# A change to a kernel

A Trainium2 kernel in raw Bass. Each change is traced through the code before it is run; then its result is given, and at the end why.

## The inputs

The reference program's inputs, by name, type and shape:

~~~text
L0_attn_hidden_states: float32 [4, 512, 256]
L0_attn_norm1_w: float32 [256]
L0_attn_in_proj_w: float32 [256, 1288]
L0_attn_conv_w: float32 [768, 4]
L0_attn_conv_b: float32 [768]
L0_attn_dt_bias: float32 [8]
L0_attn_A_log: float32 [8]
L0_attn_D_param: float32 [8]
L0_attn_mixer_norm_w: float32 [512]
L0_attn_out_proj_w: float32 [512, 256]
L0_attn_norm2_w: float32 [256]
L0_attn_gate_w: float32 [256, 704]
L0_attn_up_w: float32 [256, 704]
L0_attn_down_w: float32 [704, 256]
L0_ffn_gate_w: float32 [256, 8]
L0_ffn_w1: float32 [8, 256, 896]
L0_ffn_w2: float32 [8, 896, 256]
L0_ffn_w3: float32 [8, 256, 896]
~~~

## The kernel

This version passes the check below. Parts that the changes do not touch are left out, as marked.

~~~python
from contextlib import ExitStack
import numpy as np
import concourse.bass as bass
from concourse import mybir
P = 128
SEQS, SEQ = 4, 512
TOKENS = SEQS * SEQ
CH = SEQ // P
D = 256
KD = D // P
INNER = 512
HEADS, HD = 8, 64
STATE = 128
CONV = INNER + 2 * STATE
CB = CONV // P
TAPS = 4
PROJ = 2 * INNER + 2 * STATE + HEADS
INTER = 704
JB = -(-INTER // P)
REST = INTER - (JB - 1) * P
assert 2 * REST == P
E, TOP = 8, 2
M = 896
MB = M // P
HALF = M // 2
TILES = TOKENS * TOP // P + E - 1
LIST = TOKENS // P
SLOT_TILES = E * LIST + TILES - E - LIST + 1
EXPERT = 2 * KD * M + MB * D
EARLY = 2
LN_EPS, RMS_EPS = 1e-5, 1e-6
SERIES = 8
F32 = mybir.dt.float32
I32 = mybir.dt.int32
ALU = mybir.AluOpType
ACT = mybir.ActivationFunctionType
AX = mybir.AxisListType.X
C_ID, C_UPTO, C_AFTER, C_BEFORE, C_ONES = 0, P, 2 * P, 3 * P, 4 * P
C_RANK = 5 * P
C_LISTS = C_RANK + E
C_FULL = C_LISTS + E
C_TILE = C_FULL + LIST
C_ROW = C_TILE + TILES
C_TOKEN = C_ROW + 1
C_POW = C_TOKEN + SEQS * CH
N_CONST = C_POW + 4
V_N1, V_MN, V_N2 = 0, KD, KD + 4
V_CW = V_N2 + KD
V_CB = V_CW + CB * TAPS
V_DTB = V_CB + CB
V_ALOG = V_DTB + HEADS
V_D = V_ALOG + HEADS
N_VEC = V_D + HEADS
def constants():
    c = np.zeros((P, N_CONST), np.float32)
    r = np.arange(P)
    c[:, C_ID:C_ID + P] = np.eye(P)
    c[:, C_UPTO:C_UPTO + P] = r[:, None] <= r[None, :]
    c[:, C_AFTER:C_AFTER + P] = r[:, None] > r[None, :]
    c[:, C_BEFORE:C_BEFORE + P] = r[:, None] < r[None, :]
    c[:, C_ONES:C_ONES + P] = 1.0
# ... lines 62 to 71 left out
class Steps:
    def __init__(self, eng, sem, length):
        self.eng, self.sem, self.length = eng, sem, length
    def start(self, n):
        self.n, self.k = n, 0
    def then(self, ins):
        self.k += 1
        assert self.k <= self.length
        ins.then_inc(self.sem, 1)
        self.eng.wait_ge(self.sem, self.n * self.length + self.k)
    def end(self):
        assert self.k == self.length, (self.k, self.length)
def nth(n, per, k):
    return n * per + (k + 1)
def build(nc, hidden, vecs, consts, empty, in_proj, out_proj, gate_w, up_w, down_w,
          router_w, w1, w2, w3, out):
    xn_rows = nc.dram_tensor("xn_rows", [TOKENS + P, D], F32).ap()
    lists = nc.dram_tensor("lists", [SLOT_TILES * P, 2], F32).ap()
    ctx = ExitStack()
    with ctx:
        def sem(name):
            return ctx.enter_context(nc.semaphore(name))
        COLS = 53200
        big = ctx.enter_context(nc.sbuf_tensor("big", [P, COLS], F32))
        at = [EARLY * EXPERT]
        def cols(*shape):
            n = int(np.prod(shape))
            a = at[0]
            at[0] += n
            assert at[0] <= COLS, at[0]
            v = big[:, a:a + n]
            if len(shape) == 2:
                v = v.rearrange("p (a b) -> p a b", b=shape[1])
            if len(shape) == 3:
                v = v.rearrange("p (a b c) -> p a b c", b=shape[1], c=shape[2])
            return v
# ... lines 108 to 126 left out
        SOON = at[0] // EXPERT
# ... lines 128 to 138 left out
        junk_h = cols(D)
        dec = cols(3, CH, HEADS)
        dtx, dta, dtu, dtd, dtr, dts, dts2, dtq, dtp, dtl, dtv, dA = (cols(CH, HEADS) for _ in range(12))
        st6 = cols(CH, 6)
        mv = cols(CH, 2)
        ve, rs, rr, t4a, t4b, cur_rs, ssy, ry, vy, ssh, rh, vh, ve2, rs2 = (cols(CH) for _ in range(14))
        cur_mv = cols(CH, 2)
        st6b = cols(CH, 6)
        mv2 = cols(CH, 2)
        late_end = at[0]
        at[0] = E * EXPERT
        moe_small = at[0]
        xg = cols(KD * P)
        xT = cols(KD, P)
        sa = cols(2, HALF)
        ha = cols(MB, P)
        hTs = cols(MB, P)
        ys = cols(D)
        at[0] = max(at[0], late_end)
        cst = cols(N_CONST)
        vec = cols(N_VEC)
        wr = cols(KD, E)
        aneg = cols(HEADS)
        zero = cols(D)
        lg, rd, re_, rp, req, rsc, o1, o2, rq, sel, rpos, radr, rt = (cols(CH, E) for _ in range(13))
        rmx, rsum, rrec, rm1, rm2, p1, p2, ps12, pr12 = (cols(CH) for _ in range(9))
        rec = cols(CH, TOP, 2)
        slotf = cols(CH, TOP)
        slot = cols(CH, TOP).bitcast(I32)
        run = cols(E)
        full = cols(E, LIST)
# ... lines 170 to 172 left out
        gn = cols(E)
        ecol = cols(1)
        scol = cols(1)
        rcol = cols(1)
        ridx = cols(1).bitcast(I32)
        ge_row = cols(TILES, E)
        erowf = cols(TILES)
        erow = cols(TILES).bitcast(I32)
        recg = cols(2 * P)
        rec0 = cols(2)
        ids = cols(TILES).bitcast(I32)
        wts = cols(TILES)
        gidx = cols(1).bitcast(I32)
        sidx = cols(1).bitcast(I32)
        ident = cst[:, C_ID:C_ID + P]
        tri_upto = cst[:, C_UPTO:C_UPTO + P]
        tri_after = cst[:, C_AFTER:C_AFTER + P]
        tri_before = cst[:, C_BEFORE:C_BEFORE + P]
        ones = cst[:, C_ONES:C_ONES + P]
        def expert_cols(e, off, n):
            return big[:, bass.ds(e * EXPERT + off, n)]
        ps = ctx.enter_context(nc.psum_tensor("ps", [P, 8 * 512], F32))
        def bank(k, n=1):
            return ps[:, k * 512:(k + n) * 512]
        small_in, win_in, wout_in, wout_scaled, rest_in, x_first, x_rest = map(sem, ("small_in", "win_in", "wout_in", "wout_scaled", "rest_in", "x_first", "x_rest"))
        early_in, expert_in, lists_in, zeroed, pads_out = map(sem, ("early_in", "expert_in", "lists_in", "zeroed", "pads_out"))
        aneg_exp, aneg_ready, run_zero = map(sem, ("aneg_exp", "aneg_ready", "run_zero"))
        ln1_var, ln1_r, h_ready, hT_ps, hT0_taken, hT1_taken = map(sem, ("ln1_var", "ln1_r", "h_ready", "hT_ps", "hT0_taken", "hT1_taken"))
        cur_kept = sem("cur_kept")
        dt_ps, dt_taken, dt_abs, dt_exp, dA_ready, dec_ps, dec_taken = map(sem, ("dt_ps", "dt_taken", "dt_abs", "dt_exp", "dA_ready", "dec_ps", "dec_taken"))
        xbc_ps, tap_done, conv_taken, xc_ready = map(sem, ("xbc_ps", "tap_done", "conv_taken", "xc_ready"))
        z_ps, z_taken = map(sem, ("z_ps", "z_taken"))
        xs_ps, xs_taken, bg_ps, bg_taken, seg_ps, seg_taken = map(sem, ("xs_ps", "xs_taken", "bg_ps", "bg_taken", "seg_ps", "seg_taken"))
        mda_ready, xdt_ready, xdtd_ready, xsd_ready, em_ready = map(sem, ("mda_ready", "xdt_ready", "xdtd_ready", "xsd_ready", "em_ready"))
        off_ps, off_scaled, y_ps, y_taken, s_ps, s_taken, y3_ready, y4_ready, ssy_ready, ry_ready = map(sem, ("off_ps", "off_scaled", "y_ps", "y_taken", "s_ps", "s_taken", "y3_ready", "y4_ready", "ssy_ready", "ry_ready"))
        yT_ps, yT_taken, o_ps, o_taken, xh_ready, ssh_ready, rh_ready = map(sem, ("yT_ps", "yT_taken", "o_ps", "o_taken", "xh_ready", "ssh_ready", "rh_ready"))
        h2_ready, h2T_ps, h2T0_taken, h2T1_taken = map(sem, ("h2_ready", "h2T_ps", "h2T0_taken", "h2T1_taken"))
        gate_ps, gate_taken, up_ps, up_taken, down_ps, down_taken = map(sem, ("gate_ps", "gate_taken", "up_ps", "up_taken", "down_ps", "down_taken"))
        ln2_var, ln2_r, xn_ready, xn_out, x1_out = map(sem, ("ln2_var", "ln2_r", "xn_ready", "xn_out", "x1_out"))
        xnT_ps, xnT_taken, lg_ps, lg_taken = map(sem, ("xnT_ps", "xnT_taken", "lg_ps", "lg_taken"))
        route_d, route_e, sel_ready, pos_ps, pos_taken, rec_ready, rec_out = map(sem, ("route_d", "route_e", "sel_ready", "pos_ps", "pos_taken", "rec_ready", "rec_out"))
        ridx_ready, erow_ready, recg_in, rec0_in, recT_ps, ids_ready = map(sem, ("ridx_ready", "erow_ready", "recg_in", "rec0_in", "recT_ps", "ids_ready"))
        gidx_ready, sidx_ready, xg_in, xT_ps, xT_taken = map(sem, ("gidx_ready", "sidx_ready", "xg_in", "xT_ps", "xT_taken"))
        a_ps, a_taken, b_ps, b_taken, eT_ps, eT0_taken, eT1_taken, yd_ps, yd_taken, y_added = map(sem, ("a_ps", "a_taken", "b_ps", "b_taken", "eT_ps", "eT0_taken", "eT1_taken", "yd_ps", "yd_taken", "y_added"))
        ln1_step, dt_step, conv_step, gm_step, s_step, a_step, ln2_step, route_step, half_step, table_step = map(sem, ("ln1_step", "dt_step", "conv_step", "gm_step", "s_step", "a_step", "ln2_step", "route_step", "half_step", "table_step"))
        pool_ln1, pool_ry, pool_rh = map(sem, ("pool_ln1", "pool_ry", "pool_rh"))
        ALL = slice(0, CH)
        HALVES = ((SEQS - 1, slice(0, CH // 2)), (SEQS, slice(CH // 2, CH)))
        def over_seqs(eng, body):
            body(0, False, True)
            with eng.Fori(1, SEQS - 1) as b:
                body(b, True, True)
            body(SEQS - 1, True, False)
        block = ctx.enter_context(nc.Block())
        @block.sync
        def _(sp):
            xv = hidden.rearrange("(t p) d -> p t d", p=P)
            sp.dma_start(x[:, 0:CH, :], xv[:, 0:CH, :]).then_inc(x_first, 16)
            sp.dma_start(cst, consts).then_inc(small_in, 16)
            sp.dma_start(vec, vecs).then_inc(small_in, 16)
            sp.dma_start(win, in_proj.rearrange("(k p) n -> p k n", p=P)).then_inc(win_in, 16)
            sp.dma_start(wout, out_proj.rearrange("(k p) n -> p k n", p=P)).then_inc(wout_in, 16)
            sp.dma_start(x[:, CH:, :], xv[:, CH:, :]).then_inc(x_rest, 16)
            for w, full_part, half_part in ((gate_w, wgate, 0), (up_w, wup, REST)):
                w = w.rearrange("(k p) n -> p k n", p=P)
                sp.dma_start(full_part, w[:, :, 0:INTER - REST]).then_inc(rest_in, 16)
                sp.dma_start(wlast[:, :, half_part:half_part + REST], w[:, :, INTER - REST:INTER]).then_inc(rest_in, 16)
            sp.dma_start(wdown[:, 0:JB - 1, :], down_w[0:(JB - 1) * P, :].rearrange("(k p) n -> p k n", p=P)).then_inc(rest_in, 16)
            sp.dma_start(wdown[P - REST:P, JB - 1, :], down_w[(JB - 1) * P:INTER, :]).then_inc(rest_in, 16)
            sp.dma_start(wr, router_w.rearrange("(k p) n -> p k n", p=P)).then_inc(rest_in, 16)
            sp.dma_start(lists, empty).then_inc(lists_in, 16)
            sp.wait_ge(zeroed, 1)
            sp.dma_start(xn_rows[TOKENS:, :], zero).then_inc(pads_out, 16)
            sp.dma_start(out[TOKENS:, :], zero).then_inc(pads_out, 16)
            def load_expert(e, done):
                a = e * EXPERT
                for w, off in ((w1, 0), (w3, KD * M)):
                    sp.dma_start(big[:, a + off:a + off + KD * M].rearrange("p (k n) -> p k n", k=KD),
                                 w[e].rearrange("(k p) n -> p k n", p=P)).then_inc(done, 16)
                sp.dma_start(big[:, a + 2 * KD * M:a + EXPERT].rearrange("p (k n) -> p k n", k=MB),
                             w2[e].rearrange("(k p) n -> p k n", p=P)).then_inc(done, 16)
            def load_next(e):
                if e > EARLY:
                    sp.wait_ge(expert_in, 48 * (e - EARLY))
                load_expert(e, expert_in)
            for e in range(EARLY):
                load_expert(e, early_in)
            x1_rows = out[0:TOKENS, :].rearrange("(t p) d -> p t d", p=P)
            xn_tiles = xn_rows[0:TOKENS, :].rearrange("(t p) d -> p t d", p=P)
            def body(b, prev, nxt):
                sp.wait_ge(down_taken, nth(b, CH, CH - 1))
                sp.dma_start(x1_rows[:, bass.ds(b * CH, CH), :], x[:, bass.ds(b * CH, CH), :]).then_inc(x1_out, 16)
                sp.wait_ge(xn_ready, nth(b, 1, 0) if nxt else SEQS + 1)
                sp.dma_start(xn_tiles[:, bass.ds(b * CH, CH), :], xn).then_inc(xn_out, 16)
            body(0, False, True)
            with sp.Fori(1, SEQS - 1) as b:
                body(b, True, True)
            sp.wait_ge(o_taken, SEQS * CH)
            sp.wait_ge(ssy_ready, SEQS * CH)
            for e in range(EARLY, SOON):
                load_next(e)
            body(SEQS - 1, True, False)
            sp.wait_ge(x1_out, 16 * SEQS)
            sp.wait_ge(xn_out, 16 * SEQS)
            sp.wait_ge(lg_ps, SEQS + 1)
            sp.wait_ge(rec_out, 16 * CH * TOP * SEQS)
            sp.dma_start(rec0, lists[0:P, :]).then_inc(rec0_in, 16)
            sp.wait_ge(xg_in, 16 * 2)
            for e in range(SOON, E):
                load_next(e)
            sp.wait_ge(pads_out, 32)
            sp.wait_ge(lists_in, 16)
        @block.tensor
        def _(pe):
            mm = nc.tensor.matmul
            def transposed(out_ap, in_ap, n=P):
                return nc.tensor.transpose(out_ap, in_ap, ident[0:n, 0:n])
            def hT_(n):
                pe.wait_ge(h_ready, nth(n, 1, 0))
                for k in range(KD):
                    for t in range(CH):
                        last = transposed(bank(2 + k)[:, t * P:(t + 1) * P], h[:, t, k * P:(k + 1) * P])
                    last.then_inc(hT_ps, 1)
            def dt_(n):
                pe.wait_ge(hT0_taken, nth(n, 1, 0))
                pe.wait_ge(hT1_taken, nth(n, 1, 0))
                for t in range(CH):
                    for k in range(KD):
                        last = mm(bank(1)[:, t * HEADS:(t + 1) * HEADS], hT[:, k, t * P:(t + 1) * P],
                                  win[:, k, PROJ - HEADS:PROJ], start=(k == 0), stop=(k == KD - 1))
                last.then_inc(dt_ps, 1)
            def dec_(n):
                pe.wait_ge(dA_ready, nth(n, 1, 0))
                for i, tri in enumerate((tri_after, tri_upto, ones)):
                    last = mm(bank(1)[:, i * CH * HEADS:(i + 1) * CH * HEADS], tri,
                              dA.rearrange("p a b -> p (a b)"), start=True, stop=True)
                last.then_inc(dec_ps, 1)
            def xbc_(n, j):
                if j >= 2:
                    pe.wait_ge(conv_taken, nth(n, CB, j - 2))
                for k in range(KD):
                    last = mm(bank(4 + j % 2), win[:, k, INNER + j * P:INNER + (j + 1) * P], hT[:, k, :],
                              start=(k == 0), stop=(k == KD - 1))
                last.then_inc(xbc_ps, 1)
            def z_(b, t):
                if t >= 2:
                    pe.wait_ge(z_taken, nth(b, CH, t - 2))
                elif t == 1:
                    pe.wait_ge(dec_taken, nth(b, 1, 0))
                for k in range(KD):
                    last = mm(bank(t % 2), hT[:, k, t * P:(t + 1) * P], win[:, k, 0:INNER],
                              start=(k == 0), stop=(k == KD - 1))
                last.then_inc(z_ps, 1)
            def front(b, c, prev):
# ... lines 327 to 339 left out
                transposed(bank(3)[:, 0:P], xc[:, 4, l])
                mm(bank(3)[:, P:2 * P], xc[:, 4, l], xc[:, 5, l], start=True, stop=True).then_inc(bg_ps, 1)
            def seg_(b, c, prev):
                pe.wait_ge(mda_ready, nth(b, CH, c))
                if c > 0:
                    pe.wait_ge(seg_taken, nth(b, CH, c - 1))
                elif prev:
                    pe.wait_ge(down_taken, b * CH)
                for i in range(2):
                    last = mm(bank(4 + i), tri_after, mda[:, c % 2, i * 512:(i + 1) * 512], start=True, stop=True)
                last.then_inc(seg_ps, 1)
            def back(b, c, prev):
# ... lines 352 to 356 left out
                else:
                    pe.wait_ge(y_taken, nth(b, CH, c - 1))
                    pe.wait_ge(s_taken, nth(b, CH - 1, c - 1))
                    mm(bank(7), xc[:, 5, l], st, start=True, stop=True).then_inc(off_ps, 1)
                pe.wait_ge(em_ready, nth(b, CH, c))
                pe.wait_ge(xdt_ready, nth(b, CH, c))
# ... lines 363 to 366 left out
                if c < CH - 1:
                    pe.wait_ge(xdtd_ready, nth(b, CH - 1, c))
                    if c == 0 and not prev:
                        pe.wait_ge(z_taken, CH)
                    mm(bank(1), bg[:, c % 2, 0:P], xdtd[:, c % 2, :], start=True, stop=True).then_inc(s_ps, 1)
            def yT_(b, c):
                pe.wait_ge(y4_ready, nth(b, CH, c))
                if c > 0:
                    pe.wait_ge(o_taken, nth(b, CH, c - 1))
                for j in range(4):
                    last = transposed(bank(0)[:, j * P:(j + 1) * P], yb[:, c % 2, j * P:(j + 1) * P])
                last.then_inc(yT_ps, 1)
            def out_(b, c):
                pe.wait_ge(yT_taken, nth(b, CH, c))
                if isinstance(b, int) and b == 0 and c == 0:
                    pe.wait_ge(wout_scaled, 1)
                for k in range(4):
                    last = mm(bank(0)[:, 0:D], yTs[:, k, :], wout[:, k, :], start=(k == 0), stop=(k == 3))
                last.then_inc(o_ps, 1)
            def xnT_(n, t, b):
                if t == 0:
                    pe.wait_ge(xn_ready, nth(n, 1, 0))
                if t < CH - 1:
                    pe.wait_ge(xs_taken, nth(b, CH, t + 1))
                for k in range(KD):
                    last = transposed(bank(2)[:, k * P:(k + 1) * P], xn[:, t, k * P:(k + 1) * P])
                last.then_inc(xnT_ps, 1)
            def logits(n, t, b):
                pe.wait_ge(xnT_taken, nth(n, CH, t))
                pe.wait_ge(bg_taken, nth(b, CH, min(t + 1, CH - 1)))
                for k in range(KD):
                    last = mm(bank(3)[:, D + t * E:D + (t + 1) * E], xnT[:, k, :], wr[:, k, :], start=(k == 0), stop=(k == KD - 1))
                if t == CH - 1:
                    last.then_inc(lg_ps, 1)
            def positions(n, ts=ALL):
                pe.wait_ge(sel_ready, nth(n, 1, 0))
                s = sel[:, ts, :].rearrange("p a b -> p (a b)")
                to = slice(ts.start * E, ts.stop * E)
                mm(bank(6)[:, to], tri_before, s, start=True, stop=True)
                mm(bank(6)[:, CH * E:][:, to], ones, s, start=True, stop=True).then_inc(pos_ps, 1)
            def turn_half(part):
                n, ts = HALVES[part]
                pe.wait_ge(xn_ready, n + 1)
                if part == 1:
                    pe.wait_ge(xnT_taken, (SEQS - 1) * CH + 1)
                for k in range(KD):
                    for t in range(ts.start, ts.stop):
                        last = transposed(bank(2 + k)[:, t * P:(t + 1) * P], xn[:, t, k * P:(k + 1) * P])
                last.then_inc(xnT_ps, 1)
            def half_logits(part):
                n, ts = HALVES[part]
                pe.wait_ge(xnT_taken, (SEQS - 1) * CH + 1 + part)
                for t in range(ts.start, ts.stop):
                    for k in range(KD):
                        last = mm(bank(part)[:, t * E:(t + 1) * E], h2T[:, k, t * P:(t + 1) * P], wr[:, k, :],
                                  start=(k == 0), stop=(k == KD - 1))
                last.then_inc(lg_ps, 1)
# ... lines 424 to 473 left out
            def body(b, prev, nxt):
# ... lines 475 to 530 left out
                for j in range(JB):
                    mlp_up(b, j, nxt)
                    if prev and j == 3:
                        positions(b - 1)
                if nxt:
# ... lines 536 to 545 left out
            half_logits(1)
            for n, ts in HALVES:
                pe.wait_ge(pos_taken, n)
                positions(n, ts)
            pe.wait_ge(recg_in, 16)
            for i in range(2):
                last = transposed(bank(7)[:, i * TILES:(i + 1) * TILES],
                                  recg[0:TILES, :].rearrange("t (s two) -> t two s", two=2)[:, i, :], TILES)
            last.then_inc(recT_ps, 1)
            pe.wait_ge(erow_ready, 1)
            pe.wait_ge(ids_ready, 1)
            pe.wait_ge(early_in, 48 * EARLY)
            def xT_(i):
                pe.wait_ge(xg_in, 16 * (i + 1))
                for k in range(KD):
                    last = transposed(bank(6)[:, k * P:(k + 1) * P], xg[:, k * P:(k + 1) * P])
                last.then_inc(xT_ps, 1)
            def up(e, off, bk, done):
                for k in range(KD):
                    for n in range(2):
                        last = mm(bank(bk + n)[:, 0:HALF], xT[:, k, :], expert_cols(e, off + k * M + n * HALF, HALF),
                                  start=(k == 0), stop=(k == KD - 1))
                last.then_inc(done, 1)
            def hT_turn(i):
                pe.wait_ge(b_taken, i + 1)
                for j in range(MB):
                    last = transposed(bank(4, 2)[:, j * P:(j + 1) * P], ha[:, j, :])
                last.then_inc(eT_ps, 1)
            def down(i, first=False):
                e = pe.value_load(erow[0:1, bass.ds(i, 1)], min_val=0, max_val=E - 1)
                pe.wait_ge(eT0_taken, i + 1)
                pe.wait_ge(eT1_taken, i + 1)
                if not first:
                    pe.wait_ge(yd_taken, i)
                for j in range(MB):
                    last = mm(bank(7)[:, 0:D], hTs[:, j, :], expert_cols(e, 2 * KD * M + j * D, D),
                              start=(j == 0), stop=(j == MB - 1))
                last.then_inc(yd_ps, 1)
            def tile(i, prev, nxt, second=False):
                e = pe.value_load(erow[0:1, bass.ds(i, 1)], min_val=0, max_val=E - 1)
                pe.wait_ge(xT_taken, i + 1)
                if prev:
                    pe.wait_ge(a_taken, i)
                up(e, 0, 0, a_ps)
                if prev:
                    hT_turn(i - 1)
                up(e, KD * M, 2, b_ps)
                if nxt:
                    xT_(i + 1)
                if prev:
                    down(i - 1, second)
            xT_(0)
            tile(0, False, True)
            tile(1, True, True, True)
            with pe.Fori(EARLY, E) as i:
                pe.wait_ge(expert_in, 48 * (i - (EARLY - 1)))
                tile(i, True, True)
            with pe.Fori(E, TILES - 1) as i:
                tile(i, True, True)
            tile(TILES - 1, True, False)
            hT_turn(TILES - 1)
            down(TILES - 1)
        @block.scalar
        def _(act):
            A = nc.scalar.activation
            act.wait_ge(small_in, 32)
            A(aneg, vec[:, V_ALOG:V_ALOG + HEADS], ACT.Exp).then_inc(aneg_exp, 1)
            def hT0(n):
                act.wait_ge(hT_ps, nth(n, 2, 0))
                A(hT[:, 0, :], bank(2), ACT.Copy, scale=vec[:, V_N1:V_N1 + 1]).then_inc(hT0_taken, 1)
            def dt_e(n):
                act.wait_ge(dt_abs, nth(n, 1, 0))
                A(dtu, dta, ACT.Exp, scale=-1.0).then_inc(dt_exp, 1)
            def dec_e(n):
                act.wait_ge(dec_ps, nth(n, 1, 0))
                A(dec.rearrange("p a b c -> p (a b c)"), bank(1)[:, 0:3 * CH * HEADS], ACT.Exp).then_inc(dec_taken, 1)
            def tap(n, j):
                act.wait_ge(xbc_ps, nth(n, CB, j))
                w = V_CW + j * TAPS + TAPS - 1
                A(xc[:, j, :], bank(4 + j % 2), ACT.Identity, scale=vec[:, w:w + 1],
                  bias=vec[:, V_CB + j:V_CB + j + 1]).then_inc(tap_done, 1)
            def conv_silu(n, j):
                act.wait_ge(conv_taken, nth(n, CB, j))
                A(xc[:, j, :], xc[:, j, :], ACT.Silu).then_inc(xc_ready, 1)
            def decay(b, c):
                act.wait_ge(seg_ps, nth(b, CH, c))
                A(em[:, c % 2, :], bank(4, 2), ACT.Exp).then_inc(seg_taken, 1)
            def front(b, c):
                act.wait_ge(xs_ps, nth(b, CH, c))
                if not (isinstance(b, int) and b == 0 and c == 0):
                    act.wait_ge(xdt_ready, b * CH + c)
                    act.wait_ge(xsd_ready, b * CH + c)
                A(xs, bank(2), ACT.Copy).then_inc(xs_taken, 1)
                act.wait_ge(bg_ps, nth(b, CH, c))
                A(bg[:, c % 2, :], bank(3)[:, 0:2 * P], ACT.Copy).then_inc(bg_taken, 1)
            def x_D(b, c):
                act.wait_ge(xs_taken, nth(b, CH, c))
                if not (isinstance(b, int) and b == 0 and c < 2):
                    act.wait_ge(y_taken, b * CH + c - 1)
                for hh in range(HEADS):
                    q = slice(hh * HD, (hh + 1) * HD)
                    last = A(xsd[:, c % 2, q], xs[:, q], ACT.Copy, scale=vec[:, V_D + hh:V_D + hh + 1])
                last.then_inc(xsd_ready, 1)
            def z_silu(b, t):
                act.wait_ge(z_ps, nth(b, CH, t))
                A(sz[:, t, :], bank(t % 2), ACT.Silu).then_inc(z_taken, 1)
            def yT_copy(b, c):
                act.wait_ge(yT_ps, nth(b, CH, c))
                A(yTs.rearrange("p a b -> p (a b)"), bank(0), ACT.Copy).then_inc(yT_taken, 1)
            def xnT_copy(n, t):
                act.wait_ge(xnT_ps, nth(n, CH, t))
                A(xnT.rearrange("p k n -> p (k n)"), bank(2)[:, 0:D], ACT.Copy).then_inc(xnT_taken, 1)
            def logits_copy(n):
                act.wait_ge(lg_ps, nth(n, 1, 0))
                A(lg.rearrange("p a b -> p (a b)"), bank(3)[:, D:D + CH * E], ACT.Copy).then_inc(lg_taken, 1)
            def square_y(b, c):
                act.wait_ge(y4_ready, nth(b, CH, c))
                A(junk_y, yb[:, c % 2, :], ACT.Square, accum_out=ssy[:, c:c + 1]).then_inc(ssy_ready, 1)
            def square_h(b, c):
                act.wait_ge(o_taken, nth(b, CH, c))
                if not (isinstance(b, int) and b == 0 and c == 0):
                    act.wait_ge(ssh_ready, b * CH + c)
                A(junk_h, h1[:, c, :], ACT.Square, accum_out=ssh[:, c:c + 1]).then_inc(ssh_ready, 1)
            def route_exp(n):
                act.wait_ge(route_d, nth(n, 1, 0))
                A(re_, rd, ACT.Exp).then_inc(route_e, 1)
# ... lines 672 to 749 left out
            def xT_copy(i):
                act.wait_ge(xT_ps, i + 1)
                A(xT.rearrange("p k n -> p (k n)"), bank(6)[:, 0:D], ACT.Copy).then_inc(xT_taken, 1)
            def turn_tail(i):
                act.wait_ge(eT_ps, i + 1)
                A(hTs[:, 4:MB, :].rearrange("p a b -> p (a b)"), bank(5)[:, 0:(MB - 4) * P], ACT.Copy).then_inc(eT1_taken, 1)
            def tile(i, prev, nxt):
                act.wait_ge(a_ps, i + 1)
                if prev:
                    act.wait_ge(b_taken, i)
                A(sa, bank(0, 2).rearrange("p (a b) -> p a b", a=2)[:, :, 0:HALF], ACT.Silu).then_inc(a_taken, 1)
                if prev:
                    turn_tail(i - 1)
                if nxt:
                    xT_copy(i + 1)
# ... lines 765 to 771 left out
        def _(v):
            V = nc.vector
            idle = cols(8)
            def pass_wait(k):
                V.memset(idle[:, k:k + 1], 0.0)
            ln1 = Steps(v, ln1_step, 2)
# ... lines 778 to 782 left out
            def ln1_stats(n):
# ... lines 784 to 788 left out
                ln1.then(last)
                pass_wait(0)
                for t in range(CH):
                    last = V.bn_aggr(mv[:, t, :], st6[:, t, :])
# ... lines 793 to 795 left out
            def ln1_h(n):
                v.wait_ge(ln1_r, nth(n, 1, 0))
                for t in range(CH):
                    last = V.tensor_scalar(h[:, t, :], x[:, bass.ds(n * CH + t, 1), :].rearrange("p a d -> p (a d)"),
                                           mv[:, t, 0:1], rr[:, t:t + 1], ALU.subtract, ALU.mult)
                last.then_inc(h_ready, 1)
            def hT1(n):
                v.wait_ge(hT_ps, nth(n, 2, 1))
                V.tensor_scalar(hT[:, 1, :], bank(3), vec[:, V_N1 + 1:V_N1 + 2], None, ALU.mult).then_inc(hT1_taken, 1)
            def dt_abs_(n):
                v.wait_ge(dt_ps, nth(n, 1, 0))
                V.tensor_tensor(dtx, bank(1)[:, 0:CH * HEADS].rearrange("p (a b) -> p a b", b=HEADS),
                                vec[:, V_DTB:V_DTB + HEADS].unsqueeze(1).to_broadcast([P, CH, HEADS]), ALU.add).then_inc(dt_taken, 1)
                v.wait_ge(dt_taken, nth(n, 1, 0))
                V.scalar_tensor_tensor(dta, dtx, -1.0, dtx, ALU.mult, ALU.max).then_inc(dt_abs, 1)
# ... lines 811 to 827 left out
            def conv_taps(n, j):
                conv.start(n * CB + j)
                v.wait_ge(tap_done, nth(n, CB, j))
                for s in range(1, TAPS):
                    w = V_CW + j * TAPS + TAPS - 1 - s
                    last = V.scalar_tensor_tensor(xc[:, j, s:SEQ], bank(4 + j % 2)[:, 0:SEQ - s], vec[:, w:w + 1],
                                                  xc[:, j, s:SEQ], ALU.mult, ALU.add)
                    if s < TAPS - 1:
                        conv.then(last)
                conv.end()
                last.then_inc(conv_taken, 1)
            def heads(a):
                return a.rearrange("p (h q) -> p h q", h=HEADS)
            def over_head(a, n=HD):
                return a.unsqueeze(2).to_broadcast([P, HEADS, n])
            def front(b, c):
                v.wait_ge(bg_taken, nth(b, CH, c))
                V.tensor_tensor(gm[:, c % 2, :], bg[:, c % 2, P:2 * P], tri_upto, ALU.mult).then_inc(gm_step, 1)
                v.wait_ge(gm_step, nth(b, CH, c))
                v.wait_ge(seg_taken, nth(b, CH, c))
                V.tensor_tensor(heads(em[:, c % 2, :]), heads(em[:, c % 2, :]),
                                gm[:, c % 2, :].unsqueeze(1).to_broadcast([P, HEADS, P]), ALU.mult).then_inc(em_ready, 1)
            def off(b, c):
                v.wait_ge(off_ps, nth(b, CH - 1, c - 1))
                V.tensor_tensor(heads(yb[:, c % 2, :]), heads(bank(7)), over_head(dec[:, 1, c, :]), ALU.mult).then_inc(off_scaled, 1)
                if c < CH - 1:
                    V.tensor_tensor(heads(st), heads(st), over_head(dec[:, 2, c, :]), ALU.mult).then_inc(s_step, 1)
            def y_(b, c):
                v.wait_ge(y_ps, nth(b, CH, c))
                if c == 0:
                    v.wait_ge(xsd_ready, nth(b, CH, c))
                    V.tensor_tensor(yb[:, 0, :], xsd[:, 0, :], bank(6), ALU.add).then_inc(y_taken, 1)
                else:
                    v.wait_ge(y3_ready, nth(b, CH - 1, c - 1))
                    V.tensor_tensor(yb[:, c % 2, :], yb[:, c % 2, :], bank(6), ALU.add).then_inc(y_taken, 1)
            def state(b, c):
                if c == 0:
                    v.wait_ge(s_ps, nth(b, CH - 1, c))
                    V.tensor_copy(st, bank(1)).then_inc(s_taken, 1)
                elif c < CH - 1:
                    v.wait_ge(s_step, nth(b, CH - 2, c - 1))
                    v.wait_ge(s_ps, nth(b, CH - 1, c))
                    V.tensor_tensor(st, st, bank(1), ALU.add).then_inc(s_taken, 1)
            def decayed_x(b, c):
                v.wait_ge(xdt_ready, nth(b, CH, c))
                if c == 0:
                    v.wait_ge(dec_taken, nth(b, 1, 0))
                V.tensor_tensor(heads(xdtd[:, c % 2, :]), heads(xdt[:, c % 2, :]), over_head(dec[:, 0, c, :]), ALU.mult).then_inc(xdtd_ready, 1)
            def h1_(b, c):
                V.tensor_scalar(ab, x[:, bass.ds(b * CH + c, 1), :].rearrange("p a d -> p (a d)"),
                                cur_mv[:, c, 0:1], cur_rs[:, c:c + 1], ALU.subtract, ALU.mult).then_inc(a_step, 1)
                v.wait_ge(a_step, nth(b, CH, c))
                v.wait_ge(o_ps, nth(b, CH, c))
                v.wait_ge(ry_ready, nth(b, CH, c))
                V.scalar_tensor_tensor(h1[:, c, :], bank(0)[:, 0:D], ry[:, c:c + 1], ab, ALU.mult, ALU.add).then_inc(o_taken, 1)
                v.wait_ge(o_taken, nth(b, CH, c))
                xt = x[:, bass.ds(b * CH + c, 1), :].rearrange("p a d -> p (a d)")
                V.tensor_tensor(xt, xt, h1[:, c, :], ALU.add).then_inc(xh_ready, 1)
            def xn_(n, ts=ALL, seq=None):
                v.wait_ge(ln2_r, nth(n, 1, 0))
                seq = n if seq is None else seq
                if not (isinstance(seq, int) and seq == 0):
                    v.wait_ge(xn_out, 16 * seq)
                for t in range(ts.start, ts.stop):
                    last = V.tensor_scalar(xn[:, t, :], x[:, bass.ds(seq * CH + t, 1), :].rearrange("p a d -> p (a d)"),
                                           mv2[:, t, 0:1], rs2[:, t:t + 1], ALU.subtract, ALU.mult)
                last.then_inc(xn_ready, 1)
            def over_e(a, ts):
                return a[:, ts].unsqueeze(2).to_broadcast([P, ts.stop - ts.start, E])
            def over_t(a, ts):
                return a.unsqueeze(1).to_broadcast([P, ts.stop - ts.start, E])
            def route_max(n, ts=ALL, first=0, steps=rt_):
                steps.start(n - first)
                v.wait_ge(lg_taken, nth(n, 1, 0))
                steps.then(V.tensor_reduce(rmx[:, ts], lg[:, ts, :], AX, ALU.max))
                V.tensor_tensor(rd[:, ts, :], lg[:, ts, :], over_e(rmx, ts), ALU.subtract).then_inc(route_d, 1)
            def pick(p, most, o, m, ts, steps):
                steps.then(V.tensor_reduce(most[:, ts], p[:, ts, :], AX, ALU.max))
                steps.then(V.tensor_tensor(req[:, ts, :], p[:, ts, :], over_e(most, ts), ALU.is_equal))
                steps.then(V.tensor_tensor(rsc[:, ts, :], req[:, ts, :], over_t(cst[:, C_RANK:C_RANK + E], ts), ALU.mult))
                steps.then(V.tensor_reduce(m[:, ts], rsc[:, ts, :], AX, ALU.max))
                steps.then(V.tensor_tensor(o[:, ts, :], rsc[:, ts, :], over_e(m, ts), ALU.is_equal))
            def route_pick(n, ts=ALL, seq=None, steps=rt_):
                v.wait_ge(route_e, nth(n, 1, 0))
                steps.then(V.tensor_reduce(rsum[:, ts], re_[:, ts, :], AX, ALU.add))
# ... lines 913 to 941 left out
            def add_mlp(b, t):
                xt = x[:, bass.ds(b * CH + t, 1), :].rearrange("p a d -> p (a d)")
                v.wait_ge(down_ps, nth(b, CH, t))
                V.tensor_tensor(xt, xt, bank(4 + t % 2)[:, 0:D], ALU.add).then_inc(down_taken, 1)
                v.wait_ge(down_taken, nth(b, CH, t))
                pass_wait(1)
                V.bn_stats(st6b[:, t, :], xt).then_inc(ln2_step, 1)
            def ln2_stats(b, ts, bns, before=0):
                v.wait_ge(ln2_step, b * (CH + 1) + bns + before)
                pass_wait(2)
                for t in range(ts.start, ts.stop):
                    last = V.bn_aggr(mv2[:, t, :], st6b[:, t, :])
                last.then_inc(ln2_step, 1)
                v.wait_ge(ln2_step, b * (CH + 1) + bns + before + 1)
                V.tensor_scalar_add(ve2[:, ts], mv2[:, ts, 1], LN_EPS).then_inc(ln2_var, 1)
# ... lines 957 to 959 left out
            v.wait_ge(aneg_exp, 1)
            V.tensor_scalar(aneg, aneg, -1.0, None, ALU.mult).then_inc(aneg_ready, 1)
            v.wait_ge(aneg_ready, 1)
            ln1_stats(0)
# ... lines 964 to 970 left out
            def body(b, prev, nxt):
# ... lines 972 to 1014 left out
                v.wait_ge(h2T_ps, nth(b, 2, 1))
                V.tensor_scalar(h2T[:, 1, :], bank(7), vec[:, V_N2 + 1:V_N2 + 2], None, ALU.mult).then_inc(h2T1_taken, 1)
                if nxt:
                    conv_taps(b + 1, 4)
# ... lines 1019 to 1065 left out
            tab.end()
            V.tensor_copy(erow[0:1, :], erowf[0:1, :]).then_inc(erow_ready, 1)
            v.wait_ge(recT_ps, 1)
            V.tensor_copy(ids, bank(7)[:, 0:TILES])
            V.tensor_copy(wts, bank(7)[:, TILES:2 * TILES]).then_inc(ids_ready, 1)
            v.wait_ge(ids_ready, 1)
            def turn_head(i):
                v.wait_ge(eT_ps, i + 1)
                V.tensor_copy(hTs[:, 0:4, :].rearrange("p a b -> p (a b)"), bank(4)).then_inc(eT0_taken, 1)
            def weigh(i, first=False):
                v.wait_ge(yd_ps, i + 1)
                if not first:
                    v.wait_ge(y_added, 16 * i)
                V.tensor_scalar(ys, bank(7)[:, 0:D], wts[:, bass.ds(i, 1)], None, ALU.mult).then_inc(yd_taken, 1)
            def tile(i, prev, second=False):
                if prev:
                    turn_head(i - 1)
                v.wait_ge(b_ps, i + 1)
                v.wait_ge(a_taken, i + 1)
                V.tensor_tensor(ha.rearrange("p a b -> p (a b)").rearrange("p (a b) -> p a b", a=2), sa,
                                bank(2, 2).rearrange("p (a b) -> p a b", a=2)[:, :, 0:HALF], ALU.mult).then_inc(b_taken, 1)
                if prev:
                    weigh(i - 1, second)
# ... lines 1089 to 1095 left out
        def _(g):
            G = nc.gpsimd
            idle = cols(8)
            def pass_wait(k):
                G.tensor_tensor(idle[:, k:k + 1], half[:, 0:1], half[:, 0:1], ALU.add)
            half = cst[:, C_POW:C_POW + 4]
            g_ln1 = Steps(g, pool_ln1, 4)
            def heads(a):
                return a.rearrange("p (h q) -> p h q", h=HEADS)
            def over_head(a, n=HD):
                return a.unsqueeze(2).to_broadcast([P, HEADS, n])
            def ln1_scale(n):
                g.wait_ge(ln1_var, nth(n, 1, 0))
                g_ln1.start(n)
                g_ln1.then(G.tensor_tensor(rs, ve, half, ALU.pow))
                g_ln1.then(G.tensor_tensor(t4a, rs, rs, ALU.mult))
                g_ln1.then(G.tensor_tensor(t4b, t4a, mv[:, :, 1], ALU.mult))
                pass_wait(0)
            def rms_scale(n):
                G.tensor_scalar(t4a, t4b, 1.0, RMS_EPS, ALU.mult, ALU.add).then_inc(pool_rh, 1)
                g.wait_ge(pool_rh, nth(n, 1, 0))
                g_ln1.then(G.tensor_tensor(t4b, t4a, half, ALU.pow))
                g_ln1.end()
                G.tensor_tensor(rr, rs, t4b, ALU.mult).then_inc(ln1_r, 1)
            def masked_dA(n, c):
                g.wait_ge(dA_ready, nth(n, 1, 0))
                if not (isinstance(n, int) and n == 0 and c < 2):
                    g.wait_ge(seg_ps, n * CH + c - 1)
                G.tensor_tensor(heads(mda[:, c % 2, :]), tri_upto.unsqueeze(1).to_broadcast([P, HEADS, P]),
                                over_head(dA[:, c, :], P), ALU.mult).then_inc(mda_ready, 1)
            def scaled_x(b, c):
                g.wait_ge(xs_taken, nth(b, CH, c))
                G.tensor_tensor(heads(xdt[:, c % 2, :]), heads(xs), over_head(dtv[:, c, :]), ALU.mult).then_inc(xdt_ready, 1)
            def plus_x_D(b, c):
                g.wait_ge(xsd_ready, nth(b, CH, c))
                g.wait_ge(off_scaled, nth(b, CH - 1, c - 1))
                G.tensor_tensor(yb[:, c % 2, :], yb[:, c % 2, :], xsd[:, c % 2, :], ALU.add).then_inc(y3_ready, 1)
            def gated(b, c):
                g.wait_ge(y_taken, nth(b, CH, c))
                if c == 0:
                    g.wait_ge(z_taken, nth(b, CH, CH - 1))
                G.tensor_tensor(yb[:, c % 2, :], yb[:, c % 2, :], sz[:, c, :], ALU.mult).then_inc(y4_ready, 1)
            def scale_y(b, c):
                g.wait_ge(ssy_ready, nth(b, CH, c))
                pass_wait(1)
                G.tensor_scalar(vy[:, c:c + 1], ssy[:, c:c + 1], 1.0 / INNER, RMS_EPS, ALU.mult, ALU.add).then_inc(pool_ry, 1)
                g.wait_ge(pool_ry, nth(b, CH + 1, c))
                G.tensor_tensor(ry[:, c:c + 1], vy[:, c:c + 1], half[:, 0:1], ALU.pow).then_inc(ry_ready, 1)
            def scatter(n, ts=ALL):
                g.wait_ge(lists_in, 16)
                g.wait_ge(rec_ready, nth(n, 1, 0))
                if not isinstance(n, int):
                    pass_wait(2)
                for t in range(ts.start, ts.stop):
                    for k in range(TOP):
                        G.indirect_dma_start(lists, bass.IndirectOffsetOnAxis(ap=slot[:, t, k:k + 1], axis=0),
                                             rec[:, t, k, :], None).then_inc(rec_out, 16)
            ln1_scale(0)
            rms_scale(0)
# ... lines 1155 to 1160 left out
            def body(b, prev, nxt):
                scaled_x(b, 0)
                for c in range(CH):
# ... lines 1164 to 1171 left out
                    if nxt and c == 1:
                        ln1_scale(b + 1)
                    if nxt and c == 2:
                        rms_scale(b + 1)
                scale_y(b, CH - 1)
                g.wait_ge(ssh_ready, nth(b, CH, CH - 1))
                pass_wait(3)
                G.tensor_scalar(vh, ssh, 1.0 / D, RMS_EPS, ALU.mult, ALU.add).then_inc(pool_ry, 1)
                g.wait_ge(pool_ry, nth(b, CH + 1, CH))
                G.tensor_tensor(rh, vh, half, ALU.pow).then_inc(rh_ready, 1)
                if nxt:
                    masked_dA(b + 1, 0)
                    masked_dA(b + 1, 1)
                if prev:
                    scatter(b - 1)
                for n, ts in ([(b, ALL)] if nxt else HALVES):
                    g.wait_ge(ln2_var, nth(n, 1, 0))
                    G.tensor_tensor(rs2[:, ts], ve2[:, ts], half[:, ts], ALU.pow).then_inc(ln2_r, 1)
            over_seqs(g, body)
            for n, ts in HALVES:
                scatter(n, ts)
            g.wait_ge(rec_out, 16 * CH * TOP * SEQS)
            g.wait_ge(ridx_ready, 1)
            G.indirect_dma_start(recg[0:TILES, :], None, lists.rearrange("(t s) two -> t (s two)", s=P),
                                 bass.IndirectOffsetOnAxis(ap=ridx[0:TILES, :], axis=0)).then_inc(recg_in, 16)
            g.wait_ge(xn_out, 16 * SEQS)
            g.wait_ge(x1_out, 16 * SEQS)
            g.wait_ge(pads_out, 32)
            def gather(i, first=False):
                G.tensor_copy(gidx, rec0[:, 0:1] if first else ids[:, bass.ds(i, 1)]).then_inc(gidx_ready, 1)
                g.wait_ge(gidx_ready, i + 1)
                pass_wait(4)
                G.indirect_dma_start(xg, None, xn_rows, bass.IndirectOffsetOnAxis(ap=gidx, axis=0)).then_inc(xg_in, 16)
            def add_rows(i, first=False):
                g.wait_ge(yd_taken, i + 1)
                if not first:
                    g.wait_ge(y_added, 16 * i)
                    pass_wait(5)
                G.tensor_copy(sidx, ids[:, bass.ds(i, 1)]).then_inc(sidx_ready, 1)
                g.wait_ge(sidx_ready, i + 1)
                pass_wait(6)
                G.indirect_dma_start(out, bass.IndirectOffsetOnAxis(ap=sidx, axis=0), ys, None,
                                     compute_op=ALU.add, bounds_check=TOKENS + P - 1, oob_is_err=True).then_inc(y_added, 16)
            g.wait_ge(rec0_in, 16)
            gather(0, True)
            g.wait_ge(ids_ready, 1)
            g.wait_ge(xT_ps, 1)
            gather(1)
            g.wait_ge(xT_ps, 2)
            gather(2)
            add_rows(0, True)
            with g.Fori(1, TILES - 2) as i:
                g.wait_ge(xT_ps, i + 2)
                pass_wait(7)
                gather(i + 2)
                add_rows(i)
            add_rows(TILES - 2)
            add_rows(TILES - 1)
            g.wait_ge(y_added, 16 * TILES)
_VECTORS = ("L0_attn_norm1_w", "L0_attn_mixer_norm_w", "L0_attn_norm2_w")
def kernel(**inputs):
    import concourse.bacc as bacc
    from concourse.bass_utils import run_bass_kernel_spmd
    a = {k: np.asarray(v) for k, v in inputs.items()}
    def down_partitions(v):
        return v.reshape(-1, P).T
    def all_partitions(v):
        return np.broadcast_to(v[None, :], (P, v.shape[0]))
    conv_w = a["L0_attn_conv_w"].reshape(CB, P, TAPS).transpose(1, 0, 2).reshape(P, CB * TAPS)
    vecs = np.concatenate(
        [down_partitions(a[n]) for n in _VECTORS]
        + [conv_w, down_partitions(a["L0_attn_conv_b"])]
        + [all_partitions(a[n]) for n in ("L0_attn_dt_bias", "L0_attn_A_log", "L0_attn_D_param")], axis=1)
    consts, empty = constants()
    arrays = {
        "hidden": a["L0_attn_hidden_states"].reshape(TOKENS, D), "vecs": vecs, "consts": consts, "empty": empty,
        "in_proj": a["L0_attn_in_proj_w"], "out_proj": a["L0_attn_out_proj_w"], "gate": a["L0_attn_gate_w"],
        "up": a["L0_attn_up_w"], "down": a["L0_attn_down_w"], "router": a["L0_ffn_gate_w"],
        "w1": a["L0_ffn_w1"], "w2": a["L0_ffn_w2"], "w3": a["L0_ffn_w3"],
    }
    arrays = {f"in_{k}": np.ascontiguousarray(v) for k, v in arrays.items()}
    nc = bacc.Bacc("TRN2", target_bir_lowering=False, num_devices=1)
    args = [nc.dram_tensor(k, v.shape, mybir.dt.from_np(v.dtype), kind="ExternalInput").ap() for k, v in arrays.items()]
    out = nc.dram_tensor("out_rows", (TOKENS + P, D), F32, kind="ExternalOutput").ap()
# ... lines 1256 to 1259 left out
~~~

## The check

Each version is built for the chip and then run in the instruction-level simulator with its race detector on. The run must end, and the outputs must be finite and agree with the reference within bounds. A version can fail by a data race, a semaphore race, a deadlock, NaN or inf, wrong values, a read of memory that it has not written, or a refusal by the build. The simulator fills memory that was never written with NaN and refuses most reads of bytes that still belong to an earlier tile.

## Change 1, to the kernel above

~~~diff
--- before.py
+++ after.py
@@ -28,6 +28,7 @@
 SLOT_TILES = E * LIST + TILES - E - LIST + 1
 EXPERT = 2 * KD * M + MB * D
 EARLY = 2
+assert EARLY % 2 == 0 and E % 2 == 0 and TILES % 2 == 1
 LN_EPS, RMS_EPS = 1e-5, 1e-6
 SERIES = 8
 F32 = mybir.dt.float32
@@ -148,7 +149,7 @@
         late_end = at[0]
         at[0] = E * EXPERT
         moe_small = at[0]
-        xg = cols(KD * P)
+        xg = cols(2, KD * P)
         xT = cols(KD, P)
         sa = cols(2, HALF)
         ha = cols(MB, P)
@@ -182,7 +183,7 @@
         rec0 = cols(2)
         ids = cols(TILES).bitcast(I32)
         wts = cols(TILES)
-        gidx = cols(1).bitcast(I32)
+        gidx = cols(2).bitcast(I32)
         sidx = cols(1).bitcast(I32)
         ident = cst[:, C_ID:C_ID + P]
         tri_upto = cst[:, C_UPTO:C_UPTO + P]
@@ -212,7 +213,8 @@
         xnT_ps, xnT_taken, lg_ps, lg_taken = map(sem, ("xnT_ps", "xnT_taken", "lg_ps", "lg_taken"))
         route_d, route_e, sel_ready, pos_ps, pos_taken, rec_ready, rec_out = map(sem, ("route_d", "route_e", "sel_ready", "pos_ps", "pos_taken", "rec_ready", "rec_out"))
         ridx_ready, erow_ready, recg_in, rec0_in, recT_ps, ids_ready = map(sem, ("ridx_ready", "erow_ready", "recg_in", "rec0_in", "recT_ps", "ids_ready"))
-        gidx_ready, sidx_ready, xg_in, xT_ps, xT_taken = map(sem, ("gidx_ready", "sidx_ready", "xg_in", "xT_ps", "xT_taken"))
+        gidx_ready, sidx_ready, xT_ps, xT_taken = map(sem, ("gidx_ready", "sidx_ready", "xT_ps", "xT_taken"))
+        xg_in = tuple(map(sem, ("xg0_in", "xg1_in")))
         a_ps, a_taken, b_ps, b_taken, eT_ps, eT0_taken, eT1_taken, yd_ps, yd_taken, y_added = map(sem, ("a_ps", "a_taken", "b_ps", "b_taken", "eT_ps", "eT0_taken", "eT1_taken", "yd_ps", "yd_taken", "y_added"))
         ln1_step, dt_step, conv_step, gm_step, s_step, a_step, ln2_step, route_step, half_step, table_step = map(sem, ("ln1_step", "dt_step", "conv_step", "gm_step", "s_step", "a_step", "ln2_step", "route_step", "half_step", "table_step"))
         pool_ln1, pool_ry, pool_rh = map(sem, ("pool_ln1", "pool_ry", "pool_rh"))
@@ -277,7 +279,8 @@
             sp.wait_ge(lg_ps, SEQS + 1)
             sp.wait_ge(rec_out, 16 * CH * TOP * SEQS)
             sp.dma_start(rec0, lists[0:P, :]).then_inc(rec0_in, 16)
-            sp.wait_ge(xg_in, 16 * 2)
+            for half in range(2):
+                sp.wait_ge(xg_in[half], 16)
             for e in range(SOON, E):
                 load_next(e)
             sp.wait_ge(pads_out, 32)
@@ -555,11 +558,13 @@
             pe.wait_ge(erow_ready, 1)
             pe.wait_ge(ids_ready, 1)
             pe.wait_ge(early_in, 48 * EARLY)
-            def xT_(i):
-                pe.wait_ge(xg_in, 16 * (i + 1))
+            def xT_(pair, half):
+                pe.wait_ge(xg_in[half], 16 * (pair + 1))
                 for k in range(KD):
-                    last = transposed(bank(6)[:, k * P:(k + 1) * P], xg[:, k * P:(k + 1) * P])
+                    last = transposed(bank(6)[:, k * P:(k + 1) * P], xg[:, half, k * P:(k + 1) * P])
                 last.then_inc(xT_ps, 1)
+            def expert_of(i):
+                return pe.value_load(erow[0:1, bass.ds(i, 1)], min_val=0, max_val=E - 1)
             def up(e, off, bk, done):
                 for k in range(KD):
                     for n in range(2):
@@ -571,8 +576,7 @@
                 for j in range(MB):
                     last = transposed(bank(4, 2)[:, j * P:(j + 1) * P], ha[:, j, :])
                 last.then_inc(eT_ps, 1)
-            def down(i, first=False):
-                e = pe.value_load(erow[0:1, bass.ds(i, 1)], min_val=0, max_val=E - 1)
+            def down(i, e, first=False):
                 pe.wait_ge(eT0_taken, i + 1)
                 pe.wait_ge(eT1_taken, i + 1)
                 if not first:
@@ -581,8 +585,11 @@
                     last = mm(bank(7)[:, 0:D], hTs[:, j, :], expert_cols(e, 2 * KD * M + j * D, D),
                               start=(j == 0), stop=(j == MB - 1))
                 last.then_inc(yd_ps, 1)
-            def tile(i, prev, nxt, second=False):
-                e = pe.value_load(erow[0:1, bass.ds(i, 1)], min_val=0, max_val=E - 1)
+            def tile(pair, half, prev, nxt, second=False):
+                i = pair * 2 + half
+                e = expert_of(i)
+                if prev:
+                    e_down = expert_of(i - 1)
                 pe.wait_ge(xT_taken, i + 1)
                 if prev:
                     pe.wait_ge(a_taken, i)
@@ -591,20 +598,22 @@
                     hT_turn(i - 1)
                 up(e, KD * M, 2, b_ps)
                 if nxt:
-                    xT_(i + 1)
-                if prev:
-                    down(i - 1, second)
-            xT_(0)
-            tile(0, False, True)
-            tile(1, True, True, True)
-            with pe.Fori(EARLY, E) as i:
-                pe.wait_ge(expert_in, 48 * (i - (EARLY - 1)))
-                tile(i, True, True)
-            with pe.Fori(E, TILES - 1) as i:
-                tile(i, True, True)
-            tile(TILES - 1, True, False)
+                    xT_(pair + half, 1 - half)
+                if prev:
+                    down(i - 1, e_down, second)
+            xT_(0, 0)
+            tile(0, 0, False, True)
+            tile(0, 1, True, True, True)
+            with pe.Fori(EARLY // 2, E // 2) as pair:
+                for half in range(2):
+                    pe.wait_ge(expert_in, 48 * (pair * 2 + (half - (EARLY - 1))))
+                    tile(pair, half, True, True)
+            with pe.Fori(E // 2, TILES // 2) as pair:
+                for half in range(2):
+                    tile(pair, half, True, True)
+            tile(TILES // 2, 0, True, False)
             hT_turn(TILES - 1)
-            down(TILES - 1)
+            down(TILES - 1, expert_of(TILES - 1))
         @block.scalar
         def _(act):
             A = nc.scalar.activation
@@ -1197,11 +1206,12 @@
             g.wait_ge(xn_out, 16 * SEQS)
             g.wait_ge(x1_out, 16 * SEQS)
             g.wait_ge(pads_out, 32)
-            def gather(i, first=False):
-                G.tensor_copy(gidx, rec0[:, 0:1] if first else ids[:, bass.ds(i, 1)]).then_inc(gidx_ready, 1)
+            def gather(i, odd, first=False):
+                at_half = gidx[:, odd:odd + 1]
+                G.tensor_copy(at_half, rec0[:, 0:1] if first else ids[:, bass.ds(i, 1)]).then_inc(gidx_ready, 1)
                 g.wait_ge(gidx_ready, i + 1)
                 pass_wait(4)
-                G.indirect_dma_start(xg, None, xn_rows, bass.IndirectOffsetOnAxis(ap=gidx, axis=0)).then_inc(xg_in, 16)
+                G.indirect_dma_start(xg[:, odd, :], None, xn_rows, bass.IndirectOffsetOnAxis(ap=at_half, axis=0)).then_inc(xg_in[odd], 16)
             def add_rows(i, first=False):
                 g.wait_ge(yd_taken, i + 1)
                 if not first:
@@ -1213,18 +1223,20 @@
                 G.indirect_dma_start(out, bass.IndirectOffsetOnAxis(ap=sidx, axis=0), ys, None,
                                      compute_op=ALU.add, bounds_check=TOKENS + P - 1, oob_is_err=True).then_inc(y_added, 16)
             g.wait_ge(rec0_in, 16)
-            gather(0, True)
+            gather(0, 0, True)
             g.wait_ge(ids_ready, 1)
+            gather(1, 1)
             g.wait_ge(xT_ps, 1)
-            gather(1)
-            g.wait_ge(xT_ps, 2)
-            gather(2)
+            pass_wait(7)
+            gather(2, 0)
             add_rows(0, True)
-            with g.Fori(1, TILES - 2) as i:
-                g.wait_ge(xT_ps, i + 2)
-                pass_wait(7)
-                gather(i + 2)
-                add_rows(i)
+            with g.Fori(0, TILES // 2 - 1) as pair:
+                for odd in range(2):
+                    i = pair * 2 + (odd + 1)
+                    g.wait_ge(xT_ps, i + 1)
+                    pass_wait(7)
+                    gather(i + 2, 1 - odd)
+                    add_rows(i)
             add_rows(TILES - 2)
             add_rows(TILES - 1)
             g.wait_ge(y_added, 16 * TILES)
~~~

### Trace

1. Hunks in order.
 - Constants: a new assert on EARLY, E and TILES.
 - Layout: `xg` becomes `cols(2, KD * P)`, and `gidx` becomes two int columns.
 - Semaphores: `xg_in` becomes a tuple of xg0_in and xg1_in.
 - SP: one wait for 32 becomes two waits for 16, before experts SOON..7 are loaded.
 - PE: `xT_(pair, half)` and `expert_of` are new, `down` takes `e`, `tile(pair, half, ...)` loads both experts first, and the loops run over pairs.
 - Pool: `gather(i, odd)` picks a half of `xg` and of `gidx`. Gather 1 moves ahead of `wait_ge(xT_ps, 1)`, and the loop runs over pairs.

2. Constants. TOKENS = 2048, so TILES = 2048*2/128 + 7 = 39. EARLY = 2 and E = 8 are even and 39 is odd, so the assert holds. TILES // 2 = 19.

3. Space. EXPERT = 3584 + 1792 = 5376, so the MoE buffers start at column 43008. They were 256+256+896+896+896+256 = 3456 columns and ended at 46464; now they end at 46720. The tail starts at `max(at[0], late_end)`. Its printed parts are cst 732, vec 62, wr 16, aneg 8, zero 256, routing 416+36+16+8+8, run 8, full 128, gn 8, four single columns, ge_row 312, erowf and erow 78, recg 256, rec0 2, ids and wts 78, gidx 2, sidx 1 and two `idle` of 8, about 2451. That gives about 49171 of 53200 plus three left-out lines, if the MoE end is the larger. If `late_end` is the larger, growth is between 1 and 256 columns and the exact total cannot be formed. In bytes, 53200*4 = 212800, below 208 KiB. No overflow is shown.

4. PE indices. `i = pair * 2 + half`. The static calls give i = 0 and 1. `Fori(1, 4)` gives 2..7, `Fori(4, 19)` gives 8..37, and `tile(19, 0)` gives 38. Every tile runs once. `xT_(pair + half, 1 - half)`: from i=0 it is (0,1), tile 1; from i=1 it is (1,0), tile 2; from i=20 (pair 10) it is (10,1), tile 21; from i=37 it is (19,0), tile 38. The expert wait is `48 * (pair * 2 + (half - 1))`: 48 at i=2, 96 at i=3, 288 at i=7. Experts 2..7 give 6*48 = 288, so the last wait can be met.

5. Pool indices. Static gathers are 0, 1 and 2 in halves 0, 1, 0. The loop has pair 0..17 and i = 1..36, gathering 3..38. At i=1, odd=0 gives gather(3, 1); at i=2, odd=1 gives gather(4, 0); at i=36, gather(38, 0). Parity matches `xT_`. `add_rows` covers 0, then 1..36, then 37 and 38. The final `16 * TILES` is reached.

6. Can gather i+2 overwrite `xg` while tile i is still being transposed? It stands behind `g.wait_ge(xT_ps, i + 1)`. PE's `last.then_inc(xT_ps, 1)` makes the count i+1 when tile i's second transpose ends. For gather(2), `wait_ge(xT_ps, 1)` covers tile 0. Gather 1 has a fresh half, so it needs no transpose wait.

7. Can a partial completion of one gather satisfy another's wait? The Trainium skill's DMA page warns that two DMAs in flight on one semaphore can mix their counts. Gathers 0 and 1 may now be in flight together, but they increment xg0_in and xg1_in. Gather 2 is issued only after PE passed `xg_in[0] >= 16` and transposed. Hence at most one gather per semaphore is in flight. Values: tile 38 waits for 16*20 = 320, and gathers 0,2..38 are twenty. Tile 37 waits for 16*19 = 304, and gathers 1,3..37 are nineteen.

8. `gidx`. Could a copy replace an index that a DMA still reads? Gather 1 writes column 1 while gather 0 reads column 0, which is disjoint. Gather i+2 writes tile i's column only after xT_ps i+1, which PE raises after that gather's full count. `gidx_ready` rises in gather order 0,1,2,3, and `wait_ge(gidx_ready, i + 1)` asks 2 for gather 1 and 39 for gather 38. Each `at_half` is a [P,1] slice and `xg[:, odd, :]` is [P,256], legal for an indirect DMA in SBUF.

9. Does gather 1 read `ids` too early? `g.wait_ge(ids_ready, 1)` stands directly in front, and VectorE increments it on the `wts` copy, after the `ids` copy in its in-order stream. Its `xn_rows` source is covered by the waits on `xn_out` and `pads_out` higher up.

10. Does half 1 (columns 43264..43520) hit live late-phase data? ids_ready follows recT_ps. PE issues that transpose after all matmuls of the layer and after `positions`. VectorE has then finished its layer work, ACT's results that VectorE and Pool consume (route_e, ssh_ready, lg_taken) are complete, and Pool has waited for `xn_out` and `x1_out`. ACT's unseen tail is left out, but no printed ACT late-buffer access stays open. `xT`, `sa`, `ha`, `hTs` and `ys` shift by 256 columns and are first written later still, behind xT_ps 1 or after.

11. The SP gate. Formerly xg_in 32 implied gather 1, hence also `xT_ps >= 1`. Is something now unguarded when experts SOON..7 overwrite late buffers? The lost edge is PE's first token transpose, which reads `xg` and writes bank 6, outside columns below 43008. PE's earlier work is covered through recT_ps and ids_ready, which gather 1 still waits for. Both halves are waited for, and neither 16 can be met by gather 2 or 3 in part, as step 7 shows. The gate still holds.

12. Deadlock. Gather 1 no longer depends on PE's first token transpose. In tile i+1, PE needs gather i+2 before `down(i)`. Pool issues gather i+2 before `add_rows(i)` waits for `yd_taken`, and its own wait xT_ps i+1 was met one tile earlier. At i=37 and 38 no gather remains. No cycle appears.

13. Bank 6. `xT_` of the next tile follows `pe.wait_ge(xT_taken, i + 1)` in the same tile, so ACT has taken the previous transpose. `down` and `hT_turn` keep their waits.

14. Two loaded experts. `e` is used in both `up` calls and `e_down` in `down`. Does an earlier load read `erow` too soon? `pe.wait_ge(erow_ready, 1)` stands before every tile, and `erow` is never rewritten. i - 1 is at least 1 in the first loop. The last `down` gets `expert_of(38)`. Register pressure on PE grows: four loads per loop body and more address expressions. Nothing printed bounds it, and the Trainium skill does not say how many registers exist.

15. Names. In Pool `half` stays the constant slice, since the loop there uses `odd`. In SP and PE `half` is a fresh local. The printed uses of `xg_in` are all indexed; left-out lines cannot be checked. `pass_wait(7)` writes column 7 of an 8-column `idle`.

16. Weighing. Counts, parities, halves and trip bounds agree, and no fault was reached. The riskiest access is gather 1's earlier write into the second half of `xg`, over late-phase columns. `g.wait_ge(ids_ready, 1)` closes it. What remains uncertain is the column total and PE registers. The forecast is that the version passes.

Verdict before the run: it passes the check (chance of passing: 87 in 100).

### Result

The version passed the check. It also gave the right result on a Trainium2 chip.

## Why change 1 passed

A near version failed with a semaphore race:

~~~text
SemaphoreRace: PE (I-1153) waits for semaphore $197 xg_in >= 16, which can be met by Pool (I-4597) (incremented it to 16) and also by Pool (I-4604) (incremented it to 32): on hardware the wait may pass after either.
~~~

From that version to this one (the hunks that bear on the fault; 4 others are left out):

~~~diff
--- before.py
+++ after.py
@@ -213,5 +214,6 @@
         route_d, route_e, sel_ready, pos_ps, pos_taken, rec_ready, rec_out = map(sem, ("route_d", "route_e", "sel_ready", "pos_ps", "pos_taken", "rec_ready", "rec_out"))
         ridx_ready, erow_ready, recg_in, rec0_in, recT_ps, ids_ready = map(sem, ("ridx_ready", "erow_ready", "recg_in", "rec0_in", "recT_ps", "ids_ready"))
-        gidx_ready, sidx_ready, xg_in, xT_ps, xT_taken = map(sem, ("gidx_ready", "sidx_ready", "xg_in", "xT_ps", "xT_taken"))
+        gidx_ready, sidx_ready, xT_ps, xT_taken = map(sem, ("gidx_ready", "sidx_ready", "xT_ps", "xT_taken"))
+        xg_in = tuple(map(sem, ("xg0_in", "xg1_in")))
         a_ps, a_taken, b_ps, b_taken, eT_ps, eT0_taken, eT1_taken, yd_ps, yd_taken, y_added = map(sem, ("a_ps", "a_taken", "b_ps", "b_taken", "eT_ps", "eT0_taken", "eT1_taken", "yd_ps", "yd_taken", "y_added"))
         ln1_step, dt_step, conv_step, gm_step, s_step, a_step, ln2_step, route_step, half_step, table_step = map(sem, ("ln1_step", "dt_step", "conv_step", "gm_step", "s_step", "a_step", "ln2_step", "route_step", "half_step", "table_step"))
@@ -278,5 +280,6 @@
             sp.wait_ge(rec_out, 16 * CH * TOP * SEQS)
             sp.dma_start(rec0, lists[0:P, :]).then_inc(rec0_in, 16)
-            sp.wait_ge(xg_in, 16 * 2)
+            for half in range(2):
+                sp.wait_ge(xg_in[half], 16)
             for e in range(SOON, E):
                 load_next(e)
@@ -556,6 +559,6 @@
             pe.wait_ge(ids_ready, 1)
             pe.wait_ge(early_in, 48 * EARLY)
-            def xT_(i, half):
-                pe.wait_ge(xg_in, 16 * (i + 1))
+            def xT_(pair, half):
+                pe.wait_ge(xg_in[half], 16 * (pair + 1))
                 for k in range(KD):
                     last = transposed(bank(6)[:, k * P:(k + 1) * P], xg[:, half, k * P:(k + 1) * P])
@@ -1203,10 +1207,10 @@
             g.wait_ge(x1_out, 16 * SEQS)
             g.wait_ge(pads_out, 32)
-            def gather(i, half, first=False):
-                at_half = gidx[:, half:half + 1]
+            def gather(i, odd, first=False):
+                at_half = gidx[:, odd:odd + 1]
                 G.tensor_copy(at_half, rec0[:, 0:1] if first else ids[:, bass.ds(i, 1)]).then_inc(gidx_ready, 1)
                 g.wait_ge(gidx_ready, i + 1)
                 pass_wait(4)
-                G.indirect_dma_start(xg[:, half, :], None, xn_rows, bass.IndirectOffsetOnAxis(ap=at_half, axis=0)).then_inc(xg_in, 16)
+                G.indirect_dma_start(xg[:, odd, :], None, xn_rows, bass.IndirectOffsetOnAxis(ap=at_half, axis=0)).then_inc(xg_in[odd], 16)
             def add_rows(i, first=False):
                 g.wait_ge(yd_taken, i + 1)
~~~

The riskiest place is the pair of gathers now in flight together: Pool issues `gather(1, 1)` before `g.wait_ge(xT_ps, 1)`, so gather 0 may still be landing. Separate halves of `xg` and `gidx` keep the bytes apart, and `.then_inc(xg_in[odd], 16)` keeps the counts apart.

Before `gather(2, 0)` comes `g.wait_ge(xT_ps, 1)`. PE raises that count only after `pe.wait_ge(xg_in[half], 16 * (pair + 1))` and both transposes of tile 0. The same holds for every later `gather(i + 2, 1 - odd)`, so each semaphore and each half has one gather in flight.

The near version split the buffer but kept one `xg_in`. Its message says the wait `xg_in >= 16` could be met by I-4597, counted to 16, or by I-4604, counted to 32. These are likely gathers 0 and 1; the message gives no source lines.

The rule is in both message and skill. The Trainium skill's page on DMA says a transfer's 16 increments come from engines that finish independently, so two transfers sharing a semaphore can fill one count before either has fully landed. PE could then transpose an incomplete half 0. The near version on a chip: not run.

The trace in hindsight. The forecast was right. Step 7 decided it: two semaphores, at most one gather in flight on each, twenty gathers to 320 and nineteen to 304, all of which recount correctly.

Step 12 is false in "was met one tile earlier". `xT_(pair + half, 1 - half)` for tile i is issued inside tile i-1, so `xT_ps` reaches i+1 two tiles before tile i+1. The absence of a cycle stands.

Step 10 rested partly on ACT lines left out, and step 3 on an unknown `late_end`. The build settles the column total and the register doubt of step 14; the clean simulator run found no conflict over half 1, and the chip gave the right result.

To carry over. When a second indirect gather is allowed in flight and each gather is waited for on its own, check that the completion semaphore is split along with the buffer and index, and that the next gather on each semaphore is ordered after a consumer's wait for the previous full count, or after the increments that make up that count.
